# A change to a kernel

A Trainium2 kernel in raw Bass. Each change is traced through the code before it is run; then its result is given, and at the end why.

## The inputs

From the reference program:

~~~python
kernel_name = 'mk_xattn_ffn_d2_seqx_r8_354c93'
~~~

The reference program's inputs, by name, type and shape:

~~~text
x: float32 [8, 256, 128]
ctx_1024: float32 [8, 512, 128]
mask_Bx1x1xS2_ff0: float32 [8, 1, 1, 512]
L0_xattn_wq: float32 [128, 128]
L0_xattn_bq: float32 [128]
L0_xattn_wk: float32 [128, 128]
L0_xattn_bk: float32 [128]
L0_xattn_wv: float32 [128, 128]
L0_xattn_bv: float32 [128]
L0_xattn_wo: float32 [128, 128]
L0_xattn_bo: float32 [128]
L0_ffn_gate_w: float32 [32, 128]
L0_ffn_gate_bias: float32 [32]
L0_ffn_expert_gate: float32 [32, 64, 128]
L0_ffn_expert_up: float32 [32, 64, 128]
L0_ffn_expert_down: float32 [32, 128, 64]
L0_ffn_shared_gate: float32 [128, 128]
L0_ffn_shared_up: float32 [128, 128]
L0_ffn_shared_down: float32 [128, 128]
L1_xattn_Wq: float32 [128, 128]
L1_xattn_bq: float32 [128]
L1_xattn_Wk: float32 [128, 128]
L1_xattn_bk: float32 [128]
L1_xattn_Wv: float32 [128, 128]
L1_xattn_bv: float32 [128]
L1_xattn_Wo: float32 [128, 128]
L1_xattn_bo: float32 [128]
L1_ffn_router_DE: float32 [128, 8]
L1_ffn_w1_eDF: float32 [8, 128, 352]
L1_ffn_w3_eDF: float32 [8, 128, 352]
L1_ffn_w2_eFD: float32 [8, 352, 128]
L1_ffn_ws1_DF: float32 [128, 352]
L1_ffn_ws3_DF: float32 [128, 352]
L1_ffn_ws2_FD: float32 [352, 128]
~~~

## The kernel

This version passes the check below. Parts that the changes do not touch are left out, as marked.

~~~python
import itertools
import math
from contextlib import ExitStack
import concourse.bass as bass
from concourse import mybir
FP32 = mybir.dt.float32
F32R = mybir.dt.float32r
BF16 = mybir.dt.bfloat16
I32 = mybir.dt.int32
ALU = mybir.AluOpType
ACT = mybir.ActivationFunctionType
AX = mybir.AxisListType
P = 128
B, SQ, SK, D, H = 8, 256, 512, 128, 16
HD = D // H
PAIRS = H // 2
T = B * SQ
TT = T // P
QT = SQ // P
KC = SK // P
CT = B * KC
EPS = 1e-5
SCALE = 1.0 / math.sqrt(HD)
TERMS = [(0, 0), (0, 1), (1, 0), (0, 2), (2, 0), (1, 1)]
HROWS = HD * len(TERMS)
MASK_ROW = 2 * HROWS
MAX_ROW = MASK_ROW + 3
STACK = MAX_ROW + 3
VC = HD + 1
E0, I0, GROUPS = 32, 64, 4
EP = E0 // 2
E1, F1 = 8, 352
FC = [(0, 128), (128, 128), (256, 96)]
BLK = 512
NB = T // BLK
START1 = 18
W1 = 3
NR = 2
EARLY = 5
FAST = lambda tick, layer: tick % 2 or (layer and tick % 8 == 0)
BT = BLK // P
TILES = T // P + E1 - 1
ORDER = 16 + E1 + TT + E1 * E1 + TILES + TT
BIG = 1e30
class Queue:
    def __init__(self, engine, sem):
        self.engine, self.sem, self.count, self.seen = engine, sem, 0, {}
    def after(self, *events):
        for event in events:
            if event is None:
                continue
            if isinstance(event, list):
                self.after(*event)
                continue
            sem, value = event
            if self.seen.get(sem.name, 0) < value:
                self.engine.wait_ge(sem, value)
                self.seen[sem.name] = value
    def run(self, instruction):
        instruction.then_inc(self.sem, 1)
        self.count += 1
        return self.sem, self.count
class Transfers:
    def __init__(self, sem):
        self.sem, self.count = sem, 0
    def start(self, queue, out, in_):
        queue.engine.dma_start(out, in_).then_inc(self.sem, 16)
        self.count += 16
        return self.sem, self.count
    def scatter(self, queue, out, rows, in_):
        queue.engine.indirect_dma_start(out, bass.IndirectOffsetOnAxis(ap=rows, axis=0), in_, None).then_inc(self.sem, 16)
        self.count += 16
        return self.sem, self.count
def build(nc, A, out):
    stack = ExitStack()
    with stack:
        def sem(name):
            return stack.enter_context(nc.semaphore(name))
        def sbuf(name, shape, dt, scope=stack):
            return scope.enter_context(nc.sbuf_tensor(name, shape, dt))
        pe = Queue(nc.tensor, sem("pe_done"))
        act = Queue(nc.scalar, sem("act_done"))
        dve = Queue(nc.vector, sem("dve_done"))
        pool = Queue(nc.gpsimd, sem("pool_done"))
        sp = Queue(nc.sync, sem("sp_done"))
        engines = (pe, act, dve, pool, sp)
        def transfers(name):
            return Transfers(sem(name))
        x = sbuf("x", [P, TT, D], FP32)
        ident = sbuf("ident", [P, P], FP32)
        ident16 = sbuf("ident16", [P, P], BF16)
        order = sbuf("order", [P, ORDER], FP32)
        before16 = sbuf("before16", [P, 2, P], BF16)
# ... lines 94 to 97 left out
        wnat = sbuf("wnat", [P, 5, D], FP32)
        col = sbuf("col", [P, 4], FP32)
# ... lines 100 to 122 left out
        kstack = [sbuf(f"kstack{i}", [P, PAIRS, SK], BF16) for i in range(3)]
        qstack = [sbuf(f"qstack{i}", [P, H, SQ], BF16) for i in range(3)]
        scope = ExitStack()
        aw = sbuf("aw", [P, 5, 2, D], F32R, scope)
        ctxT = sbuf("ctxT", [P, 2, SK], F32R, scope)
        xqT = sbuf("xqT", [P, 2, SQ], F32R, scope)
        kparts = sbuf("kparts", [P, 3, 2, SK], BF16, scope)
        qparts = sbuf("qparts", [P, 3, SQ], BF16, scope)
        vaug = sbuf("vaug", [P, 3 * KC, H * VC + 23], FP32, scope)
        rscope = ExitStack()
        maskp = sbuf("maskp", [B, 3, SK], BF16, rscope)
        rscope.close()
        rope = sbuf("rope", [P, 2, SK], FP32, scope)
        work = sbuf("work", [P, 3, SK], FP32, scope)
        xn = sbuf("xn", [P, 4, D], FP32, scope)
# ... lines 138 to 148 left out
        mask8 = sbuf("mask8", [B, 2, SK], FP32, mscope)
# ... lines 150 to 173 left out
        def psum(name, banks):
            return stack.enter_context(nc.psum_tensor(name, [P, 512 * banks], FP32))
        bank = [psum(f"bank{i}", 1)[:, :] for i in range(8)]
        NS, NT = 3, 2
        S0, T0, O, M0, M1 = 0, NS, NS + NT, 6, 7
        SIDE = 5
        free = [None] * 8
        def advance(jobs):
            for job in list(jobs):
                if next(job, "end") == "end":
                    jobs.remove(job)
        def to_the_end(steps):
            while True:
                try:
                    next(steps)
                except StopIteration as end:
                    return end.value
        def everybody():
            ends = [(q.sem, q.count) for q in engines if q.count]
            for q in engines:
                q.after(*ends)
        def parts3(hi, whi, wlo, xhi, xlo):
            nc.tensor.matmul(hi, whi, xhi, start=True, stop=False)
            nc.tensor.matmul(hi, whi, xlo, start=False, stop=False)
            return pe.run(nc.tensor.matmul(hi, wlo, xhi, start=False, stop=True))
        def split(src, hi, lo, ready):
            act.after(ready)
            a = act.run(nc.scalar.activation(hi, src, ACT.Copy))
            dve.after(ready, a)
            return dve.run(nc.vector.tensor_tensor(lo, src, hi.bitcast(FP32), ALU.subtract))
        ld_x, ld_const, ld_w = transfers("ld_x"), transfers("ld_const"), transfers("ld_w")
        ld_ctx = [transfers(f"ld_ctx{i}") for i in range(2)]
        x_ready = ld_x.start(sp, x[:, :, :], A["x"])
        ld_const.start(act, ident[:, :], A["c_ident"])
        ld_const.start(act, before16[:, :, :], A["c_before"].bitcast(BF16))
        const_ready = ld_const.start(act, order[:, :], A["c_order"])
        dve.after(const_ready)
        ident_ready = dve.run(nc.vector.tensor_copy(ident16[:, :], ident[:, :]))
        exponent = dve.run(nc.vector.memset(rstd[:, 1, :], -0.5))
        ld_k = [transfers(f"ld_k{i}") for i in range(3)]
        ld_q = [transfers(f"ld_q{i}") for i in range(3)]
        ld_m = [transfers(f"ld_m{i}") for i in range(2)]
        ld_mask, ld_zero = transfers("ld_mask"), transfers("ld_zero")
        ld_ffn, ld_ones = transfers("ld_ffn"), transfers("ld_ones")
        for i in range(3):
            q = dve if i == 0 else pool
            zeros_set = q.run(q.engine.memset(qstack[i][:, :, :].bitcast(FP32)[0:MASK_ROW], 0.0))
            ld_ones.start(act, qstack[i][MASK_ROW:STACK, :, :], A["c_ones"].bitcast(BF16).rearrange("r (h n) -> r h n", h=H))
            ones_set = ld_ones.start(act, kstack[i][MASK_ROW:STACK, :, :], A["c_ones"].bitcast(BF16).rearrange("r (g n) -> r g n", g=PAIRS))
        rows_in = nc.dram_tensor("rows_in", (TILES * P, D + 1), FP32, kind="Internal").ap()
        rows_out = nc.dram_tensor("rows_out", (T + TILES * P, D), FP32, kind="Internal").ap()
        ld_rows = [transfers(f"ld_rows{i}") for i in range(-(-TILES // 4))]
        ld_back = [transfers(f"ld_back{i}") for i in range(NB)]
        ld_empty = transfers("ld_empty")
        stacks_set = [(dve.sem, dve.count), zeros_set, ones_set]
        def ln_statistics(tiles, x_done):
            dve.after(x_done)
            for t in tiles:
                e = dve.run(nc.vector.bn_stats(stats[:, t, :], x[:, t, :]))
            dve.after(e)
            for t in tiles:
                e = dve.run(nc.vector.bn_aggr(mv[:, t, :], stats[:, t, :]))
            ts = slice(tiles[0], tiles[-1] + 1)
            pool.after(e, exponent)
            e = pool.run(nc.gpsimd.tensor_scalar(rstd[:, 0, ts], mv[:, ts, 1], EPS, None, ALU.add))
            pool.after(e)
            return pool.run(nc.gpsimd.tensor_tensor(rstd[:, 2, ts], rstd[:, 0, ts], rstd[:, 1, ts], ALU.pow))
        def ln_apply(q, tiles, slot, ready, xn_read):
            q.after(ready, xn_read)
            for i, t in enumerate(tiles):
                e = q.run(q.engine.tensor_scalar(xn[:, slot + i, :], x[:, t, :], mv[:, t, 0:1],
                                                    rstd[:, 2, t:t + 1], ALU.subtract, ALU.mult))
            return e
        def xattn(layer, x_ready):
            pre = f"L{layer}_"
            rope_on = layer == 1
            kinds = 4 if rope_on else 2
            ctx_loaded = ld_ctx[0].start(sp, ctx_nat[:, :], A["ctxT"][:, 0:SK])
            ld_w.start(sp, wnat[:, :, :], A[pre + "w"])
            ld_w.start(sp, wo[:, :], A[pre + "wo"])
            ld_w.start(sp, col[:, :], A[pre + "b"])
            ld_w.start(sp, bv[:, :], A[pre + "bv"].partition_broadcast(P))
            w_ready = ld_w.start(sp, bo[:, :], A[pre + "bo"].partition_broadcast(P))
            if rope_on:
                w_ready = ld_w.start(sp, rope[:, :, :], A["c_rope"])
            else:
                w_ready = ld_w.start(sp, mask8[:, 0, :], A["mask"])
            yield
            pool.run(nc.gpsimd.memset(vaug[:, :, HD:H * VC:VC], 1.0))
            v_set = pool.run(nc.gpsimd.memset(vaug[:, :, H * VC:], 1.0))
            yield from itertools.repeat(None, 4 * layer)
            dve.after(w_ready)
            act.after(w_ready)
            e = dve.run(nc.vector.tensor_scalar(wnat[:, 0:kinds:2, :], wnat[:, 0:kinds:2, :], SCALE, None, ALU.mult))
            e2 = dve.run(nc.vector.tensor_scalar(col[:, 0:kinds:2], col[:, 0:kinds:2], SCALE, None, ALU.mult))
            dve.after(e2)
            aw_ready = split(wnat[:, :, :], aw[:, :, 0, :], aw[:, :, 1, :], e)
            if layer == 0:
                e = dve.run(nc.vector.tensor_scalar(mask8[:, 0, :], mask8[:, 0, :], -1e9, None, ALU.mult))
                for i in range(3):
                    dve.after(e)
                    e = dve.run(nc.vector.tensor_copy(maskp[:, i, :], mask8[:, i % 2, :]))
                    if i < 2:
                        dve.after(e)
                        e = dve.run(nc.vector.tensor_tensor(mask8[:, 1 - i % 2, :], mask8[:, i % 2, :], maskp[:, i, :], ALU.subtract))
                mask_ready = e
            else:
                dve.after(w_ready)
                sp.after(dve.run(nc.vector.memset(work[0:3, 0, :].bitcast(BF16)[:, 0:SK], 0.0)))
                for i in range(3):
                    mask_ready = ld_zero.start(sp, kstack[i][MASK_ROW:MASK_ROW + 3, :, :],
                                               work[0:3, 0, :].bitcast(BF16)[:, 0:SK].unsqueeze(1).to_broadcast([3, PAIRS, SK]))
            mask_rows = MAX_ROW if layer == 0 else MASK_ROW
            k_loaded, q_loaded, m_loaded, stack_read = {}, {}, {}, {}
            o_read, o_step, mT_event = {}, {}, {}
            exp_done, pv_done, o_copied, s_last = {}, {}, {}, {}
            k_parts, q_parts, v_ready, x_ln, x_free = {}, {}, {}, {}, {}
            work_read = [mask_ready if layer else None, None]
            ctx_state = {"loaded": {0: ctx_loaded}, "kv_read": None, "xq_read": None}
            xn_read = [None, None]
            def stack_loads(b, which):
                i = b % 3
                if which == "k":
                    sp.after(k_parts[b], stacks_set, mask_ready, stack_read.get(b - 3))
                    for n, (_, part) in enumerate(TERMS):
                        for r in range(2):
                            row = HROWS * r + HD * n
                            k_loaded[b] = ld_k[i].start(sp, kstack[i][row:row + HD, :, :], kparts[64 * r:64 * r + 64, part, b % 2, :])
                    if layer == 0:
                        for m in range(3):
                            k_loaded[b] = ld_k[i].start(sp, kstack[i][MASK_ROW + m:MASK_ROW + m + 1, :, :],
                                                        maskp[b:b + 1, m:m + 1, :].to_broadcast([1, PAIRS, SK]))
                else:
                    sp.after(q_parts[b], stacks_set, stack_read.get(b - 3))
                    for n, (part, _) in enumerate(TERMS):
                        for r in range(2):
                            row = HROWS * r + HD * n
                            q_loaded[b] = ld_q[i].start(sp, qstack[i][row:row + HD, r::2, :], qparts[64 * r:64 * r + 64, part, :])
            def prep_context(b):
                e = ctx_state["loaded"][b]
                act.after(e, ctx_state["kv_read"], aw_ready)
                a = act.run(nc.scalar.activation(ctxT[:, 0, :], ctx_nat[:, :], ACT.Copy))
                yield
                pool.after(e, a, v_set)
                e = ctx_state["split"] = pool.run(nc.gpsimd.tensor_tensor(ctxT[:, 1, :], ctx_nat[:, :], ctxT[:, 0, :].bitcast(FP32), ALU.subtract))
                yield
                if b + 1 < B:
                    sp.after(e)
                    ctx_state["loaded"][b + 1] = ld_ctx[(b + 1) % 2].start(sp, ctx_nat[:, :], A["ctxT"][:, (b + 1) * SK:(b + 2) * SK])
            def prep_ln(b):
                while b * SQ // BLK not in x_ready:
                    yield
                x_ln[b] = ln_statistics([QT * b, QT * b + 1], x_ready[b * SQ // BLK])
                yield
                yield
                e = ln_apply(pool, [QT * b, QT * b + 1], 0, x_ln[b], xn_read[0])
                x_ln[b] = e
                pool.after(e, w_ready)
                xs = x[:, QT * b:QT * b + QT, :]
                x_free[b] = pool.run(nc.gpsimd.tensor_tensor(xs, xs, bo[:, :].unsqueeze(1).to_broadcast([P, QT, D]), ALU.add))
                yield
            def prep_k(b):
                hi, mid, lo = (kparts[:, i, b % 2, :] for i in range(3))
                pe.after(ctx_state["split"], aw_ready, free[M1])
                e = parts3(bank[M1], aw[:, 1, 0, :], aw[:, 1, 1, :], ctxT[:, 0, :], ctxT[:, 1, :])
                yield
# ... lines 340 to 349 left out
                else:
# ... lines 351 to 355 left out
                    side.append(k_low_parts(b, r, work[:, 0, :]))
            def k_low_parts(b, ready, rest):
                hi, mid, lo = (kparts[:, i, b % 2, :] for i in range(3))
                yield
                act.after(ready)
                a = act.run(nc.scalar.activation(mid, rest, ACT.Copy))
                yield
                pool.after(a)
                k_parts[b] = work_read[0] = pool.run(nc.gpsimd.tensor_tensor(lo, rest, mid, ALU.subtract))
                yield
                stack_loads(b, "k")
            def k_rotated_parts(b, ready):
                hi, mid, lo = (kparts[:, i, b % 2, :] for i in range(3))
                pool.after(ready)
# ... lines 370 to 378 left out
                yield from k_low_parts(b, r, work[:, 1, :])
            def prep_v(b):
                pe.after(free[M1])
                for c in range(KC):
                    tok = slice(c * P, (c + 1) * P)
                    e = parts3(bank[M1][:, tok], ctxT[:, 0, tok], ctxT[:, 1, tok], aw[:, 4, 0, :], aw[:, 4, 1, :])
                ctx_state["kv_read"] = e
                yield
                dve.after(e, v_set, pv_done.get(KC * (b - 3) + 3))
                free[M1] = v_ready[b] = dve.run(nc.vector.tensor_tensor(
                    vaug[:, KC * (b % 3):KC * (b % 3 + 1), 0:H * VC].rearrange("p c (h v) -> p c h v", v=VC)[:, :, :, 0:HD],
                    bank[M1].rearrange("p (c h v) -> p c h v", c=KC, v=HD),
                    bv[:, :].rearrange("p (h v) -> p h v", v=HD).unsqueeze(1).to_broadcast([P, KC, H, HD]), ALU.add))
            def prep_x_transpose(b):
                pe.after(x_ln[b], free[M1], ident_ready)
                for i in range(QT):
                    e = pe.run(nc.tensor.transpose(bank[M1][:, i * P:(i + 1) * P], xn[:, i, :], ident[:, :]))
                xn_read[0] = e
                yield
                act.after(e, ctx_state["xq_read"])
                a = act.run(nc.scalar.activation(xqT[:, 0, :], bank[M1][:, 0:SQ], ACT.Copy))
                yield
                dve.after(e, a)
                free[M1] = ctx_state["xq"] = dve.run(nc.vector.tensor_tensor(xqT[:, 1, :], bank[M1][:, 0:SQ], xqT[:, 0, :].bitcast(FP32), ALU.subtract))
            def prep_q(b):
                pe.after(ctx_state["xq"], free[M1])
                q, qr = bank[M1][:, 0:SQ], bank[M1][:, SQ:2 * SQ]
                e = parts3(q, aw[:, 0, 0, :], aw[:, 0, 1, :], xqT[:, 0, :], xqT[:, 1, :])
                if rope_on:
                    e = parts3(qr, aw[:, 2, 0, :], aw[:, 2, 1, :], xqT[:, 0, :], xqT[:, 1, :])
                ctx_state["xq_read"] = e
                hi, mid, lo = (qparts[:, i, :] for i in range(3))
                w0, w1 = work[:, 2, 0:SQ], work[:, 2, SQ:2 * SQ]
                yield
                if rope_on:
                    dve.after(e, work_read[1])
                    dve.run(nc.vector.scalar_tensor_tensor(w0, q, col[:, 0:1], rope[:, 0, 0:SQ], ALU.add, ALU.mult))
                    free[M1] = e = dve.run(nc.vector.scalar_tensor_tensor(w1, qr, col[:, 2:3], rope[:, 1, 0:SQ], ALU.add, ALU.mult))
                    pool.after(e)
                    e = pool.run(nc.gpsimd.tensor_tensor(w0, w0, w1, ALU.add))
                    yield
                    act.after(e, q_loaded.get(b - 1))
                    a = act.run(nc.scalar.activation(hi, w0, ACT.Copy))
                    yield
                    pool.after(a)
                    r = pool.run(nc.gpsimd.tensor_tensor(w1, w0, hi, ALU.subtract))
                else:
                    act.after(e, q_loaded.get(b - 1))
                    a = act.run(nc.scalar.activation(hi, q, ACT.Identity, bias=col[:, 0:1]))
                    yield
                    dve.after(a, work_read[1])
                    free[M1] = r = dve.run(nc.vector.scalar_tensor_tensor(w1, q, col[:, 0:1], hi, ALU.add, ALU.subtract))
                yield
                act.after(r)
                a = act.run(nc.scalar.activation(mid, w1, ACT.Copy))
                yield
                pool.after(a)
                q_parts[b] = work_read[1] = pool.run(nc.gpsimd.tensor_tensor(lo, w1, mid, ALU.subtract))
                yield
                stack_loads(b, "q")
            side = []
            def prep(b):
                for job in (prep_context, prep_ln, prep_k, prep_v, prep_x_transpose, prep_q):
                    yield from job(b)
                    yield
            s_count = 0
            s_banks = [S0 + i for i in range(NS)]
            def scores_max(b, h, qt, banks=s_banks):
                nonlocal s_count
                n = banks[s_count % len(banks)]
                s_count += 1
                i = b % 3
                pe.after(k_loaded[b], q_loaded[b], free[n])
                e = pe.run(nc.tensor.matmul(bank[n], qstack[i][0:mask_rows, h, qt * P:(qt + 1) * P],
                                            kstack[i][0:mask_rows, h // 2, :], start=True, stop=True))
                dve.after(e)
                free[n] = dve.run(nc.vector.tensor_reduce(negmax[:, b % 2, h, qt:qt + 1], bank[n], AX.X, ALU.max, negate=True))
                s_last[b, h // 8] = free[n]
            def max_parts(b, half):
                hs = slice(8 * half, 8 * half + 8)
                nm = negmax[:, b % 2, hs, :].rearrange("p h q -> p q h")
                mp = mparts[:, half]
                pool.after(s_last[b, half])
                e = pool.run(nc.gpsimd.tensor_copy(mp[:, :, 0, :], nm))
                pool.after(e)
                e = pool.run(nc.gpsimd.tensor_tensor(mrest[:, :, :], nm, mp[:, :, 0, :], ALU.subtract))
                pool.after(e)
                e = pool.run(nc.gpsimd.tensor_copy(mp[:, :, 1, :], mrest[:, :, :]))
                pool.after(e)
                mT_event[b, half] = pool.run(nc.gpsimd.tensor_tensor(mp[:, :, 2, :], mrest[:, :, :], mp[:, :, 1, :], ALU.subtract))
            def max_rows(b, half, n=M0):
                m16 = bank[n].bitcast(BF16)
                pe.after(mT_event[b, half], free[n])
                for qt in range(QT):
                    e = pe.run(nc.tensor.transpose(m16[0:24, qt * P:(qt + 1) * P],
                                                   mparts[:, half, qt].rearrange("p j h -> p (j h)"), ident16[:, :]))
                if n == M0:
                    yield
                act.after(e, m_loaded.get((b - 1, half)))
                free[n] = e = act.run(nc.scalar.activation(mT[:, half, :], m16[0:24, 0:SQ], ACT.Copy))
                sp.after(e)
                m_loaded[b, half] = ld_m[half].start(sp, qstack[b % 3][MAX_ROW:MAX_ROW + 3, 8 * half:8 * half + 8, :], mT[:, half, :])
            t_count = 0
            def scores_exp(b, tick):
# ... lines 483 to 493 left out
                free[n] = exp_done[b, quad, g % 2, c] = act.run(nc.scalar.activation(prob[:, turn, g % 2, c, :], bank[n], ACT.Exp))
            def values(b, quad, c):
                turn = (KC * b + quad) % 2
                pe.after(exp_done[b, quad, 0, c], exp_done[b, quad, 1, c], v_ready[b])
                if c == 0 and quad % 2 == 0:
                    pe.after(free[O])
                for j in range(4):
                    h = 4 * quad + j
                    e = nc.tensor.matmul(bank[O][32 * j:32 * j + 32, (quad % 2) * SQ:(quad % 2 + 1) * SQ],
                                         vaug[:, KC * (b % 3) + c, h * VC:h * VC + 32],
                                         prob[:, turn, j // 2, c, (j % 2) * SQ:(j % 2 + 1) * SQ],
                                         start=c == 0, stop=c == KC - 1)
                    if j == 3:
                        pv_done[KC * b + quad] = e = pe.run(e)
                if c == KC - 1 and quad % 2 == 1:
                    half = quad // 2
                    act.after(e, o_read.get((b - 2, QT - 1)))
                    free[O] = o_copied[b, half] = act.run(nc.scalar.activation(oT[:, b % 2, half, :], bank[O], ACT.Copy))
            def out_tile(b, qt, n=M0):
                pe.after(o_copied[b, 0], o_copied[b, 1], free[n])
                for k in range(4):
# ... lines 515 to 538 left out
            def next_ln(b):
                e = ln_statistics([QT * b, QT * b + 1], o_step[b, 1, "added"])
                yield
                yield
                normalised[b] = ln_apply(dve if b == B - 1 else pool, [QT * b, QT * b + 1], 2, e, xn_read[1])
                yield
            def next_transpose(b, n=M0):
                e = normalised[b]
                pe.after(e, free[n])
# ... lines 548 to 559 left out
            def wait(n):
                for _ in range(n):
                    yield
            def m0_jobs(b):
                if 0 <= b < B:
                    yield
                    yield from max_rows(b, 1)
                elif b < 0:
                    yield
                if b == B:
                    n = M1 if layer else SIDE
                    for job in (next_transpose(b - 2, n), out_tile(b - 1, 0, n), out_tile(b - 1, 1, n), next_ln(b - 1), next_transpose(b - 1, n)):
                        yield from job
                        yield
                    return
                if b >= 1:
                    if b >= 2:
                        yield from wait(W1)
                        yield from next_transpose(b - 2)
                        yield from wait(5 - W1)
                    else:
                        yield from wait(7)
                    yield from out_tile(b - 1, 0)
                    yield
                if b + 1 < B:
                    yield from wait(0 if b >= 1 else 16)
                    while (b + 1, 0) not in mT_event:
                        yield
                    yield
                    yield from max_rows(b + 1, 0)
                    yield
                if b >= 1:
                    yield from out_tile(b - 1, 1)
                    yield
                    yield from next_ln(b - 1)
            units = [(h, qt) for h in range(H) for qt in range(QT)]
            def before_heads():
# ... lines 597 to 605 left out
                for tick in range(32):
# ... lines 607 to 613 left out
                    yield
                while jobs or side:
                    advance(jobs)
                    advance(side)
                    yield
            def heads():
                for b in range(-1 if layer == 0 else 0, B):
                    jobs, fast = [m0_jobs(b)], []
                    if b == -1:
                        fast = [prep(0)]
                        while fast or side:
                            advance(fast)
                            advance(side)
                        fast = [prep(1)]
                    elif b + 2 < B:
                        fast = [prep(b + 2)]
                    if b == B - 1:
                        prepared = [(q.sem, q.count) for q in engines if q.count]
# ... lines 632 to 666 left out
        scratch = {}
        def load_ffn_weights(layer):
            if layer == 0:
                ld_ffn.start(sp, rt_nat[:, :], A["L0_router"])
# ... lines 671 to 680 left out
            scratch["set"] = ld_empty.start(sp, rows_in, A["c_rows"])
        def router_logits(n, tiles, xT_ready, experts, w_ready):
            pe.after(free[n], w_ready)
            for i, t in enumerate(tiles):
                pe.after(xT_ready[t // QT])
                tok = slice(t * P, (t + 1) * P)
                e = parts3(bank[n][:, i * experts:(i + 1) * experts], xT[:, 0, tok], xT[:, 1, tok],
                           rt_w[:, 0, 0:experts], rt_w[:, 1, 0:experts])
            return e
        class Blocks:
            def __init__(self, silu, hid, yT):
                self.silu, self.hid, self.yT = silu, hid, yT
                self.n, self.waiting, self.sums, self.y_read = 0, None, {}, None
                self.silu_read, self.hid_read = [None, None], [None] * 3
            def unit(self, blk, rows, gu, x_ready, weight, down, first, last, background=iter(())):
                i, h = self.n % 2, self.n % 3
                self.n += 1
# ... lines 698 to 712 left out
                if weight is not None:
                    dve.after(e, w)
                    free[4] = e = dve.run(nc.vector.tensor_tensor(hid, bank[4], hid, ALU.mult))
                self.waiting = (blk, rows, h, e, down, first, last)
            def flush(self):
                if self.waiting is None:
                    return
                blk, rows, h, ready, down, first, last = self.waiting
                self.waiting = None
                pe.after(ready)
                if first:
                    pe.after(free[6])
                self.hid_read[h] = e = pe.run(nc.tensor.matmul(bank[6], down, self.hid[0:rows, h, :], start=first, stop=last))
                if last:
                    act.after(e, self.y_read)
                    free[6] = self.sums[blk] = act.run(nc.scalar.activation(self.y(blk), bank[6], ACT.Copy))
            def y(self, blk):
                return self.yT[:, blk % self.yT.shape[1], :]
            def finish(self, blk):
                pe.after(self.sums[blk], free[SIDE])
                for k in range(BT):
                    e = pe.run(nc.tensor.transpose(bank[SIDE][:, k * P:(k + 1) * P], self.y(blk)[:, k * P:(k + 1) * P], ident[:, :]))
                self.y_read = e
                dve.after(e)
                xs = x[:, BT * blk:BT * blk + BT, :].rearrange("p t d -> p (t d)")
                free[SIDE] = dve.run(nc.vector.tensor_tensor(xs, bank[SIDE], xs, ALU.add))
                return free[SIDE]
        router, weights = {}, {}
        def routing(blk, xT_ready, n, function):
# ... lines 742 to 772 left out
            dve.run(nc.vector.tensor_tensor(c4[0], other, mine, ALU.is_gt))
            e = dve.run(nc.vector.tensor_tensor(c4[1], other, mine, ALU.is_equal))
            yield
            dve.after(e)
            e = dve.run(nc.vector.tensor_tensor(small[:, 2, :, :], small[:, 2, :, :],
                                                order[:, 0:16].unsqueeze(1).to_broadcast([P, BT, 16]), ALU.mult))
            dve.after(e)
            e = dve.run(nc.vector.tensor_tensor(small[:, 3, :, :], small[:, 1, :, :], small[:, 2, :, :], ALU.add))
            dve.after(e)
            e = dve.run(nc.vector.tensor_reduce(small[:, 4, :, 0:4], c4[2], AX.X, ALU.add))
            yield
            dve.after(e)
# ... lines 785 to 836 left out
            def split_weights(u):
                nat, hi = e_nat[:, u, :, :], eh[:, u, :, :]
                act.after(w_loaded)
                a = act.run(nc.scalar.activation(hi, nat, ACT.Copy))
                dve.after(w_loaded, a)
                w_ready[u] = dve.run(nc.vector.tensor_tensor(e_lo[:, u, :, :], nat, hi.bitcast(FP32), ALU.subtract))
# ... lines 843 to 863 left out
        def ffn_1(xT_ready, last_heads, heads_done, prepared):
# ... lines 865 to 868 left out
            def split_weights(u):
                return split(w_nat[:, u, :, :], gu1[:, u, :, 0, :], gu1[:, u, :, 1, :], w_loaded)
# ... lines 871 to 875 left out
            act.after(heads_done)
            def shared_units(first, count):
                for n in range(first, first + count):
                    blk, c = n // len(FC), n % len(FC)
                    f0, fn = FC[c]
                    gu = [[gu1[:, E1, i, j, f0:f0 + fn] for j in range(2)] for i in range(2)]
                    blocks.unit(blk, fn, gu, xT_ready, None, down1[0:fn, E1, c, :], c == 0, c == len(FC) - 1)
# ... lines 883 to 907 left out
            best, gate, place = (per_token[:, i, :].unsqueeze(2) for i in range(3))
            def over_experts(out, in_, op, ready):
                dve.after(ready)
                return dve.run(nc.vector.tensor_reduce(out.rearrange("p t o -> p (t o)"), in_, AX.X, op))
# ... lines 912 to 991 left out
            def turn(i):
                g = groups[i]
                n = len(g) * P
                pe.after(loaded[i], free[4])
                for k, j in enumerate(g):
                    e = pe.run(nc.tensor.transpose(bank[4][:, k * P:(k + 1) * P], rows[:, j, 0:D], ident[:, :]))
                act.after(e, gu_done.get(groups[i - 2][-1]) if i > 1 else None)
                a = act.run(nc.scalar.activation(gxT[:, i % 2, 0, 0:n], bank[4][:, 0:n], ACT.Copy))
                dve.after(e, a)
                free[4] = turned[i] = dve.run(nc.vector.tensor_tensor(gxT[:, i % 2, 1, 0:n], bank[4][:, 0:n], gxT[:, i % 2, 0, 0:n].bitcast(FP32), ALU.subtract))
                numbers_known[i] = dve.run(nc.vector.tensor_copy(token_of[:, g[0]:g[-1] + 1], rows[:, g[0]:g[-1] + 1, D]))
            gu_done, hid_ready, hidT_ready, hidT_read, hid_read, expert = {}, {}, {}, {}, {}, {}
            scattered = transfers("scattered")
            F = slice(0, F1)
# ... lines 1006 to 1020 left out
            def turn_hidden(j):
                m = j % 2
                pe.after(hid_ready[j], free[5])
                for c, (f0, fn) in enumerate(FC):
                    e = pe.run(nc.tensor.transpose(bank[5][0:fn, c * P:(c + 1) * P], mid[:, m, f0:f0 + fn], ident[:, :]))
                hid_read[j] = e
                act.after(e, hidT_read.get(j - 2))
                a = act.run(nc.scalar.activation(hid1[:, m, 0:2 * P], bank[5][:, 0:2 * P], ACT.Copy))
                dve.after(e, a)
                d = dve.run(nc.vector.tensor_copy(hid1[0:FC[2][1], m, 2 * P:3 * P], bank[5][0:FC[2][1], 2 * P:3 * P]))
                free[5] = hidT_ready[j] = d
# ... lines 1032 to 1050 left out
            for j in range(TILES + 2):
# ... lines 1052 to 1057 left out
                if j >= 2:
                    back = down(j - 2) or back if j > 2 else down(0)
            sp.after(back)
            for blk in range(NB):
                ts = slice(4 * blk, 4 * blk + 4)
                e = ld_back[blk].start(sp, gx[:, ts, 0:D], rows_out.rearrange("(t p) d -> p t d", p=P)[:, ts, :])
                dve.after(e, done[blk])
                done[blk] = dve.run(nc.vector.tensor_tensor(x[:, ts, :], gx[:, ts, 0:D], x[:, ts, :], ALU.add))
            return done
        x_loaded, layer0_done = {blk: x_ready for blk in range(NB)}, {}
        xT_ready, last_heads, prob_read, _ = to_the_end(xattn(0, x_loaded))()
        start_1 = {}
        def layer1_start():
            yield from itertools.repeat(None, START1)
            attention_done = [(q.sem, q.count) for q in engines if q.count]
            sp.after(attention_done)
            pool.after(attention_done)
            start_1["heads"] = yield from xattn(1, layer0_done)
        ffn_0(xT_ready, last_heads, prob_read, layer1_start(), layer0_done)
        everybody()
        done = ffn_1(*start_1["heads"]())
        st = transfers("store")
        for blk in range(NB):
# ... lines 1081 to 1083 left out
def constants():
    import numpy as np
    ident = np.eye(P, dtype=np.float32)
    experts = np.arange(E1)
    order = [(np.arange(4)[None, :] < np.arange(4)[:, None]).reshape(-1),
             E1 - experts,
             P * np.arange(TT),
             (experts[None, :] < experts[:, None]).reshape(-1),
             np.arange(TILES)]
    order = np.concatenate([np.tile(np.concatenate(order), (P, 1)),
# ... lines 1094 to 1096 left out
    before = np.stack([np.arange(P)[:, None] < np.arange(P)[None, :], np.ones((P, P), bool)], 1) * np.uint16(0x3F80)
    sel0 = np.zeros((96, EP, P), np.uint16)
    for part in range(3):
# ... lines 1100 to 1104 left out
    rope = np.zeros((P, 2, SK), np.float32)
    for row in range(P):
        d = row % 64 // PAIRS
        a = angle[:, d % (HD // 2)].astype(np.float64)
        rope[row, 0] = np.cos(a)
        rope[row, 1] = np.sin(a) * (-1.0 if d < HD // 2 else 1.0)
# ... lines 1111 to 1114 left out
    def tiles(v):
        return v.reshape(TT, P, D).transpose(1, 0, 2)
    def stacked(w):
        return w.reshape(*w.shape[:-1], PAIRS, 2, HD).swapaxes(-3, -2).swapaxes(-2, -1).reshape(w.shape)
    def half(w):
        return np.roll(w.reshape(*w.shape[:-1], H, HD), HD // 2, axis=-1).reshape(w.shape)
    r = {"x": tiles(a["x"]), "ctxT": a["ctx_1024"].reshape(-1, D).T, "mask": a["mask_Bx1x1xS2_ff0"].reshape(B, SK)}
    for layer, names in ((0, ["wq", "wk", "wv", "wo"]), (1, ["Wq", "Wk", "Wv", "Wo"])):
        pre = f"L{layer}_xattn_"
# ... lines 1124 to 1128 left out
    pre = "L0_ffn_"
# ... lines 1130 to 1134 left out
    pre = "L1_ffn_"
# ... lines 1136 to 1140 left out
def kernel(**inputs):
# ... lines 1142 to 1146 left out
    for name, value in {**laid_out(inputs), **constants()}.items():
        a = np.ascontiguousarray(value)
        arrays[f"in_{name}"] = a
        aps[name] = nc.dram_tensor(f"in_{name}", a.shape, mybir.dt.from_np(a.dtype), kind="ExternalInput").ap()
    out = nc.dram_tensor("out_x", (P, TT, D), FP32, kind="ExternalOutput").ap()
# ... lines 1152 to 1155 left out
~~~

## The check

Each version is built for the chip and then run in the instruction-level simulator with its race detector on. The run must end, and the outputs must be finite and agree with the reference within bounds. A version can fail by a data race, a semaphore race, a deadlock, NaN or inf, wrong values, a read of memory that it has not written, or a refusal by the build. The simulator fills memory that was never written with NaN and refuses most reads of bytes that still belong to an earlier tile.

## Change 1, to the kernel above

~~~diff
--- before.py
+++ after.py
@@ -203,15 +203,13 @@
             return dve.run(nc.vector.tensor_tensor(lo, src, hi.bitcast(FP32), ALU.subtract))
         ld_x, ld_const, ld_w = transfers("ld_x"), transfers("ld_const"), transfers("ld_w")
         ld_ctx = [transfers(f"ld_ctx{i}") for i in range(2)]
-        x_ready = ld_x.start(sp, x[:, :, :], A["x"])
-        ld_const.start(act, ident[:, :], A["c_ident"])
-        ld_const.start(act, before16[:, :, :], A["c_before"].bitcast(BF16))
-        const_ready = ld_const.start(act, order[:, :], A["c_order"])
-        dve.after(const_ready)
-        ident_ready = dve.run(nc.vector.tensor_copy(ident16[:, :], ident[:, :]))
+        ld_x0, ld_qkv = transfers("ld_x0"), transfers("ld_qkv")
+        x0_ready = ld_x0.start(sp, x[:, 0:QT, :], A["x"][:, 0:QT, :])
+        ident_loaded = ld_const.start(act, ident[:, :], A["c_ident"])
         exponent = dve.run(nc.vector.memset(rstd[:, 1, :], -0.5))
         ld_k = [transfers(f"ld_k{i}") for i in range(3)]
         ld_q = [transfers(f"ld_q{i}") for i in range(3)]
+        ld_q_first = transfers("ld_q_first")
         ld_m = [transfers(f"ld_m{i}") for i in range(2)]
         ld_mask, ld_zero = transfers("ld_mask"), transfers("ld_zero")
         ld_ffn, ld_ones = transfers("ld_ffn"), transfers("ld_ones")
@@ -226,6 +224,11 @@
         ld_back = [transfers(f"ld_back{i}") for i in range(NB)]
         ld_empty = transfers("ld_empty")
         stacks_set = [(dve.sem, dve.count), zeros_set, ones_set]
+        ld_order = transfers("ld_order")
+        ld_order.start(act, before16[:, :, :], A["c_before"].bitcast(BF16))
+        const_ready = ld_order.start(act, order[:, :], A["c_order"])
+        dve.after(ident_loaded)
+        ident_ready = dve.run(nc.vector.tensor_copy(ident16[:, :], ident[:, :]))
         def ln_statistics(tiles, x_done):
             dve.after(x_done)
             for t in tiles:
@@ -248,53 +251,61 @@
             pre = f"L{layer}_"
             rope_on = layer == 1
             kinds = 4 if rope_on else 2
+            ld_qkv.start(sp, wnat[:, :, :], A[pre + "w"])
+            qkv_ready = ld_qkv.start(sp, col[:, :], A[pre + "b"])
             ctx_loaded = ld_ctx[0].start(sp, ctx_nat[:, :], A["ctxT"][:, 0:SK])
-            ld_w.start(sp, wnat[:, :, :], A[pre + "w"])
             ld_w.start(sp, wo[:, :], A[pre + "wo"])
-            ld_w.start(sp, col[:, :], A[pre + "b"])
             ld_w.start(sp, bv[:, :], A[pre + "bv"].partition_broadcast(P))
             w_ready = ld_w.start(sp, bo[:, :], A[pre + "bo"].partition_broadcast(P))
             if rope_on:
                 w_ready = ld_w.start(sp, rope[:, :, :], A["c_rope"])
             else:
                 w_ready = ld_w.start(sp, mask8[:, 0, :], A["mask"])
+                x_ready["rest"] = ld_x.start(sp, x[:, QT:, :], A["x"][:, QT:, :])
             yield
             pool.run(nc.gpsimd.memset(vaug[:, :, HD:H * VC:VC], 1.0))
             v_set = pool.run(nc.gpsimd.memset(vaug[:, :, H * VC:], 1.0))
             yield from itertools.repeat(None, 4 * layer)
-            dve.after(w_ready)
-            act.after(w_ready)
+            dve.after(qkv_ready)
+            act.after(qkv_ready)
             e = dve.run(nc.vector.tensor_scalar(wnat[:, 0:kinds:2, :], wnat[:, 0:kinds:2, :], SCALE, None, ALU.mult))
             e2 = dve.run(nc.vector.tensor_scalar(col[:, 0:kinds:2], col[:, 0:kinds:2], SCALE, None, ALU.mult))
             dve.after(e2)
-            aw_ready = split(wnat[:, :, :], aw[:, :, 0, :], aw[:, :, 1, :], e)
             if layer == 0:
-                e = dve.run(nc.vector.tensor_scalar(mask8[:, 0, :], mask8[:, 0, :], -1e9, None, ALU.mult))
-                for i in range(3):
-                    dve.after(e)
-                    e = dve.run(nc.vector.tensor_copy(maskp[:, i, :], mask8[:, i % 2, :]))
-                    if i < 2:
+                split(wnat[:, 0:2, :], aw[:, 0:2, 0, :], aw[:, 0:2, 1, :], e)
+                aw_ready = split(wnat[:, 4, :], aw[:, 4, 0, :], aw[:, 4, 1, :], e)
+            else:
+                aw_ready = split(wnat[:, :, :], aw[:, :, 0, :], aw[:, :, 1, :], e)
+            mask = {}
+            if layer == 0:
+                def mask_parts():
+                    dve.after(w_ready)
+                    e = dve.run(nc.vector.tensor_scalar(mask8[:, 0, :], mask8[:, 0, :], -1e9, None, ALU.mult))
+                    for i in range(3):
                         dve.after(e)
-                        e = dve.run(nc.vector.tensor_tensor(mask8[:, 1 - i % 2, :], mask8[:, i % 2, :], maskp[:, i, :], ALU.subtract))
-                mask_ready = e
+                        e = dve.run(nc.vector.tensor_copy(maskp[:, i, :], mask8[:, i % 2, :]))
+                        if i < 2:
+                            dve.after(e)
+                            e = dve.run(nc.vector.tensor_tensor(mask8[:, 1 - i % 2, :], mask8[:, i % 2, :], maskp[:, i, :], ALU.subtract))
+                    mask["ready"] = e
             else:
                 dve.after(w_ready)
                 sp.after(dve.run(nc.vector.memset(work[0:3, 0, :].bitcast(BF16)[:, 0:SK], 0.0)))
                 for i in range(3):
-                    mask_ready = ld_zero.start(sp, kstack[i][MASK_ROW:MASK_ROW + 3, :, :],
+                    mask["ready"] = ld_zero.start(sp, kstack[i][MASK_ROW:MASK_ROW + 3, :, :],
                                                work[0:3, 0, :].bitcast(BF16)[:, 0:SK].unsqueeze(1).to_broadcast([3, PAIRS, SK]))
             mask_rows = MAX_ROW if layer == 0 else MASK_ROW
             k_loaded, q_loaded, m_loaded, stack_read = {}, {}, {}, {}
             o_read, o_step, mT_event = {}, {}, {}
             exp_done, pv_done, o_copied, s_last = {}, {}, {}, {}
             k_parts, q_parts, v_ready, x_ln, x_free = {}, {}, {}, {}, {}
-            work_read = [mask_ready if layer else None, None]
+            work_read = [mask.get("ready"), None]
             ctx_state = {"loaded": {0: ctx_loaded}, "kv_read": None, "xq_read": None}
             xn_read = [None, None]
             def stack_loads(b, which):
                 i = b % 3
                 if which == "k":
-                    sp.after(k_parts[b], stacks_set, mask_ready, stack_read.get(b - 3))
+                    sp.after(k_parts[b], stacks_set, mask["ready"], stack_read.get(b - 3))
                     for n, (_, part) in enumerate(TERMS):
                         for r in range(2):
                             row = HROWS * r + HD * n
@@ -304,11 +315,14 @@
                             k_loaded[b] = ld_k[i].start(sp, kstack[i][MASK_ROW + m:MASK_ROW + m + 1, :, :],
                                                         maskp[b:b + 1, m:m + 1, :].to_broadcast([1, PAIRS, SK]))
                 else:
-                    sp.after(q_parts[b], stacks_set, stack_read.get(b - 3))
+                    queues = [(sp, ld_q[i]), (pool, ld_q_first) if layer == b == 0 else (sp, ld_q[i])]
+                    loaded = {}
                     for n, (part, _) in enumerate(TERMS):
-                        for r in range(2):
+                        for r, (q, group) in enumerate(queues):
                             row = HROWS * r + HD * n
-                            q_loaded[b] = ld_q[i].start(sp, qstack[i][row:row + HD, r::2, :], qparts[64 * r:64 * r + 64, part, :])
+                            q.after(q_parts[b], stacks_set, stack_read.get(b - 3))
+                            loaded[q] = group.start(q, qstack[i][row:row + HD, r::2, :], qparts[64 * r:64 * r + 64, part, :])
+                    q_loaded[b] = list(loaded.values())
             def prep_context(b):
                 e = ctx_state["loaded"][b]
                 act.after(e, ctx_state["kv_read"], aw_ready)
@@ -321,12 +335,13 @@
                     sp.after(e)
                     ctx_state["loaded"][b + 1] = ld_ctx[(b + 1) % 2].start(sp, ctx_nat[:, :], A["ctxT"][:, (b + 1) * SK:(b + 2) * SK])
             def prep_ln(b):
-                while b * SQ // BLK not in x_ready:
-                    yield
-                x_ln[b] = ln_statistics([QT * b, QT * b + 1], x_ready[b * SQ // BLK])
-                yield
-                yield
-                e = ln_apply(pool, [QT * b, QT * b + 1], 0, x_ln[b], xn_read[0])
+                source = b * SQ // BLK if layer else "rest" if b else "first"
+                while source not in x_ready:
+                    yield
+                x_ln[b] = ln_statistics([QT * b, QT * b + 1], x_ready[source])
+                yield
+                yield
+                e = ln_apply(dve if b == 0 else pool, [QT * b, QT * b + 1], 0, x_ln[b], xn_read[0])
                 x_ln[b] = e
                 pool.after(e, w_ready)
                 xs = x[:, QT * b:QT * b + QT, :]
@@ -389,20 +404,20 @@
                     vaug[:, KC * (b % 3):KC * (b % 3 + 1), 0:H * VC].rearrange("p c (h v) -> p c h v", v=VC)[:, :, :, 0:HD],
                     bank[M1].rearrange("p (c h v) -> p c h v", c=KC, v=HD),
                     bv[:, :].rearrange("p (h v) -> p h v", v=HD).unsqueeze(1).to_broadcast([P, KC, H, HD]), ALU.add))
-            def prep_x_transpose(b):
-                pe.after(x_ln[b], free[M1], ident_ready)
+            def prep_x_transpose(b, m=M1):
+                pe.after(x_ln[b], free[m], ident_ready)
                 for i in range(QT):
-                    e = pe.run(nc.tensor.transpose(bank[M1][:, i * P:(i + 1) * P], xn[:, i, :], ident[:, :]))
+                    e = pe.run(nc.tensor.transpose(bank[m][:, i * P:(i + 1) * P], xn[:, i, :], ident[:, :]))
                 xn_read[0] = e
                 yield
                 act.after(e, ctx_state["xq_read"])
-                a = act.run(nc.scalar.activation(xqT[:, 0, :], bank[M1][:, 0:SQ], ACT.Copy))
+                a = act.run(nc.scalar.activation(xqT[:, 0, :], bank[m][:, 0:SQ], ACT.Copy))
                 yield
                 dve.after(e, a)
-                free[M1] = ctx_state["xq"] = dve.run(nc.vector.tensor_tensor(xqT[:, 1, :], bank[M1][:, 0:SQ], xqT[:, 0, :].bitcast(FP32), ALU.subtract))
-            def prep_q(b):
-                pe.after(ctx_state["xq"], free[M1])
-                q, qr = bank[M1][:, 0:SQ], bank[M1][:, SQ:2 * SQ]
+                free[m] = ctx_state["xq"] = dve.run(nc.vector.tensor_tensor(xqT[:, 1, :], bank[m][:, 0:SQ], xqT[:, 0, :].bitcast(FP32), ALU.subtract))
+            def prep_q(b, m=M1):
+                pe.after(ctx_state["xq"], free[m])
+                q, qr = bank[m][:, 0:SQ], bank[m][:, SQ:2 * SQ]
                 e = parts3(q, aw[:, 0, 0, :], aw[:, 0, 1, :], xqT[:, 0, :], xqT[:, 1, :])
                 if rope_on:
                     e = parts3(qr, aw[:, 2, 0, :], aw[:, 2, 1, :], xqT[:, 0, :], xqT[:, 1, :])
@@ -413,7 +428,7 @@
                 if rope_on:
                     dve.after(e, work_read[1])
                     dve.run(nc.vector.scalar_tensor_tensor(w0, q, col[:, 0:1], rope[:, 0, 0:SQ], ALU.add, ALU.mult))
-                    free[M1] = e = dve.run(nc.vector.scalar_tensor_tensor(w1, qr, col[:, 2:3], rope[:, 1, 0:SQ], ALU.add, ALU.mult))
+                    free[m] = e = dve.run(nc.vector.scalar_tensor_tensor(w1, qr, col[:, 2:3], rope[:, 1, 0:SQ], ALU.add, ALU.mult))
                     pool.after(e)
                     e = pool.run(nc.gpsimd.tensor_tensor(w0, w0, w1, ALU.add))
                     yield
@@ -427,7 +442,7 @@
                     a = act.run(nc.scalar.activation(hi, q, ACT.Identity, bias=col[:, 0:1]))
                     yield
                     dve.after(a, work_read[1])
-                    free[M1] = r = dve.run(nc.vector.scalar_tensor_tensor(w1, q, col[:, 0:1], hi, ALU.add, ALU.subtract))
+                    free[m] = r = dve.run(nc.vector.scalar_tensor_tensor(w1, q, col[:, 0:1], hi, ALU.add, ALU.subtract))
                 yield
                 act.after(r)
                 a = act.run(nc.scalar.activation(mid, w1, ACT.Copy))
@@ -441,6 +456,18 @@
                 for job in (prep_context, prep_ln, prep_k, prep_v, prep_x_transpose, prep_q):
                     yield from job(b)
                     yield
+            def first_prep():
+                def queries():
+                    yield from prep_ln(0)
+                    mask_parts()
+                    yield from prep_x_transpose(0, M0)
+                    yield
+                    yield from prep_q(0, M0)
+                def keys():
+                    for job in (prep_context, prep_k, prep_v):
+                        yield from job(0)
+                        yield
+                return [queries(), keys()]
             s_count = 0
             s_banks = [S0 + i for i in range(NS)]
             def scores_max(b, h, qt, banks=s_banks):
@@ -620,7 +647,7 @@
                 for b in range(-1 if layer == 0 else 0, B):
                     jobs, fast = [m0_jobs(b)], []
                     if b == -1:
-                        fast = [prep(0)]
+                        fast = first_prep()
                         while fast or side:
                             advance(fast)
                             advance(side)
@@ -1064,7 +1091,7 @@
                 dve.after(e, done[blk])
                 done[blk] = dve.run(nc.vector.tensor_tensor(x[:, ts, :], gx[:, ts, 0:D], x[:, ts, :], ALU.add))
             return done
-        x_loaded, layer0_done = {blk: x_ready for blk in range(NB)}, {}
+        x_loaded, layer0_done = {"first": x0_ready}, {}
         xT_ready, last_heads, prob_read, _ = to_the_end(xattn(0, x_loaded))()
         start_1 = {}
         def layer1_start():
~~~

### Trace

1. The hunks, in order.
- Loads: `x` splits into `x[:, 0:QT]` on `ld_x0` and, later, `x[:, QT:]` on `ld_x`. `ident` stays on `ld_const`; `before16` and `order` go to the new `ld_order`. The `ident16` copy moves below the stack memsets.
- `xattn` start: `wnat` and `col` move to `ld_qkv`. Layer 0 splits only slots 0, 1 and 4 of `aw`. The mask arithmetic becomes `mask_parts()`, with its event in `mask["ready"]`.
- `stack_loads` "q": for layer 0, b=0, the r=1 half goes on the pool queue with `ld_q_first`; `q_loaded[b]` becomes a list.
- `prep_ln`: new keys "first" and "rest"; `ln_apply` on dve for b=0.
- `prep_x_transpose` and `prep_q` take a bank `m`.
- `first_prep()` replaces `prep(0)` and uses banks M0 and M1.
- `x_loaded` starts as `{"first": x0_ready}`.

2. `x` halves. QT=2, so tiles 0..1 come on `ld_x0` (value 16) and tiles 2..15 on `ld_x` (16). In layer 0, `source` is "first" for b=0 and "rest" for b=1..7. `x_ready["rest"]` is set before the first `yield` of `xattn`, so the key exists before `prep_ln(1)`. `ln_statistics` waits for it on dve, and pool's add into `x` follows the dve event returned by `bn_aggr`. In layer 1 the source is again `b * SQ // BLK`, the key of `layer0_done`.

3. `ident`. `dve.after(ident_loaded)` stands directly before the copy, and PE waits for `ident_ready` in `prep_x_transpose`, so both `ident` and `ident16` are ordered for PE. `stacks_set` takes `dve.count` before the copy but after the memset of `qstack[0]`, which is all it needs.

4. `order` and `before16`. The old `dve.after(const_ready)` at the start covered every later dve read, such as `order[:, 0:16]` in `routing`. That wait is gone. Is there another on `const_ready`? The name is still assigned, now from `ld_order` at 32, but no printed line waits for it. The first part of `routing` and parts of both FFNs are left out, so the page neither shows the wait nor excludes it. This stays an open risk.

5. Weights. `qkv_ready` is 32 in layer 0 and 64 in layer 1, in each case the full total of DMAs started on that semaphore, so a partial completion cannot satisfy it. With `kinds` = 2, `wnat[:, 0:2:2]` scales slot 0 only. Both splits receive `e`, and act waits for it before reading. `aw_ready` is the second split's dve event. It follows the first split's subtraction, whose dve wait included act's first activation. Layer 0 reads `aw` slots 0 (queries), 1 (keys) and 4 (values) in the printed code; slots 2 and 3 belong to `rope_on`.

6. Removed `w_ready` waits on dve and act. Which reads relied on them? `bv` is read by dve in `prep_v`. Layer 0 now waits for `w_ready` inside `mask_parts`, so issue order matters. Rounds of `first_prep`: queries issue statistics in round 1, nothing in round 2, `ln_apply` in round 3, and `mask_parts` plus transposes in round 4. Keys issue the act copy in round 1, the pool subtraction in round 2, finish the context in round 3, and start `prep_k` in round 4. `prep_v` comes later, after `mask_parts` has put its wait on dve. Layer 1 has `dve.after(w_ready)` in its `else` branch. `bo` is covered by `pool.after(e, w_ready)`.

7. `wo` and `col`. The out projection follows `o_copied`, which follows `values`, which waits for `v_ready`, a dve event after the `w_ready` wait. The printed dependency thus reaches PE; the body of `out_tile` is partly left out. Act's bias read of `col` follows PE's `aw_ready` wait, and that event lies after the scaling `e2`.

8. `mask["ready"]`. Could `stack_loads(0, "k")` look it up before it exists? `prep_k` begins in round 4, after queries have run in that round, and the side job yields several times more before loading. The key exists. `mask_parts` waits between each dependent pair of dve operations. `maskp` shares its place with `rope`, which is loaded only in layer 1, after `sp.after(attention_done)`. `mask8` is in `mscope`, and what may share its bytes is left out. The printed early destinations `xn`, `work`, `vaug`, `ctxT`, `kparts` and `qparts` are allocated before it.

9. Query DMAs. `layer == b == 0` selects pool for r=1: six DMAs give `ld_q_first` 96 and `ld_q[0]` 96. Later batches put twelve on sp. `loaded` is keyed by the queue object and keeps the last event for each; `Queue.after` unpacks lists, so PE and act wait for both groups. At b=3, `ld_q[0]` rises by 192 only after `stack_read.get(0)`. Pool waits for `q_parts[0]`, `zeros_set` and `ones_set` itself. Source and destination are BF16, in SBUF, and the Trainium skill lets GpSimd issue a plain DMA.

10. Bank M0. Transposes fill columns 0..255, act and then dve read them, and dve's event becomes `free[M0]`. `prep_q` waits for it on PE, writes the same bank, act reads, and dve reads after act; the last dve event frees M0. `max_rows` waits on `free[M0]`. Keys stay on M1. No two engines meet on one bank here, the condition the Trainium skill states for PSUM collisions. `work[:, 2]` for queries is separate from `work[:, 0]` for keys.

11. `ln_apply` on dve in layer 1, b=0. `layer1_start` puts `attention_done` on sp and pool only, and `xn_read` is reset to None. Can dve overwrite `xn[:, 0:2]` while layer 0's PE still reads? dve passes `dve.after(qkv_ready)`, whose DMA was issued on sp after `sp.after(attention_done)`, and the layer 0 transposes are in those counts. Also, dve's own `dve.after(e, a)` in `prep_x_transpose(7)` already waited for them. In either layer, pool's later add into `x` waits for the dve event.

12. Deadlock. Every wait names an event issued earlier in program construction, including pool's wait for its own `q_parts[0]`, so the new interleaving closes no cycle. Four semaphores are added and no SBUF.

13. Weighing. The riskiest visible new access, the dve write of `xn` in layer 1, is closed by `dve.after(qkv_ready)` behind `sp.after(attention_done)`. The early key path is closed by `mask_parts` in round 4. What remains is the dve read of `order`, whose wait on `const_ready` could only be in omitted lines; without one it would be a data race. Printed lines establish no fault, so the forecast is a pass with that reservation.

Verdict before the run: it passes the check (chance of passing: 66 in 100).

### Result

The version failed with a data race.

~~~text
RaceCondition: Single-core race (core 0)
READ(order) without proper synchronization with prior op WRITE(order) that updates ld_order to 32, but this READ only waited on ld_order >= 0. The prior op is SDMA packets on HWDGE queue of Activation (qActDynamicHW) engines 0,1,2,3,4,5,6,7,8,9,10,11,12,13,14,15 (#8 on engine 0).
Prior Instruction I-62 : ACT DMACopy out=[dt.float32@order_set:[[143, 128], [1, 143]]] in=[dt.float32@in_c_order_set:[[143, 128], [1, 143]]] queue=qActDynamicHW mode=Copy oob_is_err=True cce_op=AluOpType.bypass single_packet=False ant_dge_precooked=True  update:S[ld_order]+=16
Current Instruction I-3851 : DVE TensorTensor wait:S[dve_done]>=423 out=[dt.float32@small_set+128:[[384, 128], [1, 64]]] in=[dt.float32@small_set+128:[[384, 128], [1, 64]], dt.float32@order_set:[[143, 128], [0, 4], [1, 16]]] op=AluOpType.mult  update:S[dve_done]++1
~~~

## Trying a fix

Step 4 found it: the DVE multiply I-3851, which reads `order[:, 0:16]`, has waited for `ld_order` at 0, not at the 32 of `const_ready`. `mask_parts` can restore one early DVE wait covering later readers, while the start stays free of it.

~~~diff
--- before.py
+++ after.py
@@ -280,5 +280,5 @@
             if layer == 0:
                 def mask_parts():
-                    dve.after(w_ready)
+                    dve.after(w_ready, const_ready)
                     e = dve.run(nc.vector.tensor_scalar(mask8[:, 0, :], mask8[:, 0, :], -1e9, None, ALU.mult))
                     for i in range(3):
~~~

`mask_parts` runs once, in the first preparation, before any routing, so every later DVE read follows both loads on `ld_order`. The ACT queue issues them earlier without a wait, so no cycle arises, and no count or space changes. Other engines reach the constants through later DVE events or `everybody()`. What remains is a fault in layer 1 that this race hid, such as a left-out reader that relied on the old `w_ready` waits. Chance of passing: 87 in 100.

The patched version passed the check.

The run confirms that the `const_ready` wait in `mask_parts` cures the race; the patched version was not run on a chip. It comes earlier than the read needs: the mask arithmetic and later DVE work now wait for both constant loads. The new early loads remain. A wait directly before the multiply in `routing` would not hold that work back, but it would cover only the reads of the constants that are ordered after it. That other engines reach the constants through DVE events rests partly on left-out lines.

## Why change 1 failed

Before the change, `const_ready` was the third DMA on `ld_const` (48), and `dve.after(const_ready)` stood ahead of all later DVE work, so every later read of `order` on that queue was covered. The wait for `ident_loaded`, 16 on `ld_const`, says nothing of `order`.

The deciding rule is from the Trainium skill: only a DMA's full semaphore increment shows that its data has landed, and engines are otherwise unsynchronised. A chip therefore has no guarantee here either.

The trace in hindsight. Step 4 reached the right place but did not settle it. It noted that the early wait was gone and that "no printed line waits for it", then treated the question as open because a wait might stand elsewhere, and step 13 forecast a pass with that reservation.

The printed code pointed more strongly to a fault than that. The old early wait made any later DVE wait for `const_ready` needless, so there was little reason for a left-out line to hold one. The diff lists every added line, and none of them waits for `const_ready`. The wait just before the read in `routing` is `dve.after(e)`, where `e` is the `is_equal` instruction's DVE event, and the message shows that no left-out line supplied the missing wait before this read.

The counts elsewhere hold: `ld_qkv` at 32 and 64, `ld_q_first` and `ld_q[0]` at 96, four added semaphores. The patched version passed with the rest of the change in place, so the check found no second fault behind the race.

To carry over. When a change moves a load to a new semaphore and deletes an early wait on the reading queue, check that each read that the old wait covered is still ordered after the new event, by a wait of its own queue or through an event of a queue that has waited; an event that is only assigned protects nothing.
